# A change to a kernel

A Trainium2 kernel in raw Bass. Each change is traced through the code before it is run; then its result is given, and at the end why.

## The inputs

The reference program's inputs, by name, type and shape:

~~~text
x: float32 [128, 64, 128]
ctx_1024: float32 [128, 64, 128]
mask_1xS2_if1: int32 [1, 64]
L0_xattn_ln1_g: float32 [128]
L0_xattn_ln1_b: float32 [128]
L0_xattn_w_qkv: float32 [384, 128]
L0_xattn_w_prj1: float32 [128, 128]
L0_xattn_b_prj1: float32 [128]
L0_xattn_ln2_g: float32 [128]
L0_xattn_ln2_b: float32 [128]
L0_xattn_w_q: float32 [128, 128]
L0_xattn_w_kv: float32 [256, 128]
L0_xattn_w_prj2: float32 [128, 128]
L0_xattn_b_prj2: float32 [128]
L0_xattn_ln3_g: float32 [128]
L0_xattn_ln3_b: float32 [128]
L0_xattn_w_fc1: float32 [512, 128]
L0_xattn_b_fc1: float32 [512]
L0_xattn_w_fc2: float32 [128, 512]
L0_xattn_b_fc2: float32 [128]
L1_xattn_norm_w: float32 [128]
L1_xattn_Wq: float32 [128, 128]
L1_xattn_Wkv: float32 [256, 128]
L1_xattn_Wo: float32 [128, 128]
L2_xattn_Wqkv: float32 [128, 384]
L2_xattn_Wo1: float32 [128, 128]
L2_xattn_bo1: float32 [128]
L2_xattn_g1: float32 [128]
L2_xattn_b1: float32 [128]
L2_xattn_Wq: float32 [128, 128]
L2_xattn_Wk: float32 [128, 128]
L2_xattn_Wv: float32 [128, 128]
L2_xattn_Wo2: float32 [128, 128]
L2_xattn_bo2: float32 [128]
L2_xattn_g2: float32 [128]
L2_xattn_b2: float32 [128]
L2_xattn_W1: float32 [128, 512]
L2_xattn_bf1: float32 [512]
L2_xattn_W2: float32 [512, 128]
L2_xattn_bf2: float32 [128]
L2_xattn_g3: float32 [128]
L2_xattn_b3: float32 [128]
L3_xattn_Wqkv: float32 [128, 384]
L3_xattn_bqkv: float32 [384]
L3_xattn_Wos: float32 [128, 128]
L3_xattn_bos: float32 [128]
L3_xattn_Wq: float32 [128, 128]
L3_xattn_bq: float32 [128]
L3_xattn_Wkv: float32 [128, 256]
L3_xattn_bkv: float32 [256]
L3_xattn_Woc: float32 [128, 128]
L3_xattn_boc: float32 [128]
L3_xattn_W1: float32 [128, 512]
L3_xattn_b1: float32 [512]
L3_xattn_W2: float32 [512, 128]
L3_xattn_b2: float32 [128]
~~~

## The kernel

This version passes the check below. Parts that the changes do not touch are left out, as marked.

~~~python
from contextlib import ExitStack
import numpy as np
import concourse.bass as bass
from concourse import mybir
F32 = mybir.dt.float32
BF16 = mybir.dt.bfloat16
I32 = mybir.dt.int32
ALU = mybir.AluOpType
ACT = mybir.ActivationFunctionType
AX_X = mybir.AxisListType.X
P = 128
SEQS, LEN, DIM = 128, 64, 128
HEADS, HD = 16, 8
HID = 512
PAIRS = SEQS * LEN // P
STREAMS = 8
ROUNDS = PAIRS // STREAMS
LAYERS = 7
PER_ROUND = LAYERS * STREAMS
QUADS, SLOTS = 4, 4
HALVES = 2
HCH = HID // P
PRE = 2
UP, DOWN = 3, 5
SCALE = float(HD) ** -0.5
MASKED = -1e30
L0_SELF, L0_CROSS, L1_CROSS, L2_SELF, L2_CROSS, L3_SELF, L3_CROSS = range(LAYERS)
CROSS = {L0_CROSS, L1_CROSS, L2_CROSS, L3_CROSS}
PRE_NORM = {L0_SELF: 1e-5, L0_CROSS: 1e-5, L1_CROSS: 1e-6, L3_SELF: 1e-6, L3_CROSS: 1e-6}
POST_NORM = {L2_SELF: (0, 1e-5), L2_CROSS: (1, 1e-5)}
MLP = {L0_CROSS: 0, L2_CROSS: 1, L3_CROSS: 2}
# ... lines 32 to 34 left out
Q_BIAS = {L0_SELF, L0_CROSS, L3_SELF, L3_CROSS}
K_BIAS = {L0_SELF, L3_SELF, L3_CROSS}
MASK = {L0_SELF: 0, L2_SELF: 1, L2_CROSS: 2}
ROW_SCALE = {L2_SELF: 0, L2_CROSS: 1}
def layer_of(j):
    return (j % PER_ROUND) // STREAMS
# ... lines 41 to 51 left out
        self.sem = sem
# ... lines 53 to 55 left out
    def at(self, r, j, m=None):
        full, rest = divmod(j, PER_ROUND)
        before = full * self.round + sum(self.per_layer[layer_of(i)] for i in range(rest))
        return r * self.round + (before + (self.per_layer[layer_of(j)] if m is None else m))
def build(nc, a, out):
    ctx = ExitStack()
    with ctx:
        def sb(name, shape, dt=F32):
            return ctx.enter_context(nc.sbuf_tensor(name, shape, dt))
        def sem(name):
            return ctx.enter_context(nc.semaphore(name))
        def signal(name, per_layer=1):
# ... lines 68 to 74 stand in the diff
        w_q = sb("w_q", [P, LAYERS, DIM])
        w_k = sb("w_k", [P, LAYERS, DIM])
        w_v = sb("w_v", [P, LAYERS, DIM])
        w_o = sb("w_o", [P, LAYERS, DIM])
        w_q_rot = sb("w_q_rot", [P, DIM])
        w_k_rot = sb("w_k_rot", [P, DIM])
        w_1 = sb("w_1", [P, len(MLP), HID])
        w_2 = sb("w_2", [P, len(MLP), HCH, DIM])
        b_q = sb("b_q", [P, LAYERS])
        b_k = sb("b_k", [P, LAYERS])
        b_v = sb("b_v", [P, LAYERS])
# ... lines 86 to 92 left out
        mask_bias = sb("mask_bias", [P, 3, LEN], BF16)
        row_scale = sb("row_scale", [P, 2])
# ... lines 95 to 108 stand in the diff
        scaled_max = sb("scaled_max", [P, HALVES, 8])
        shifted = sb("shifted", [P, HALVES, 512])
        probs = sb("probs", [P, HALVES, 4, P])
        pv_sb = sb("pv_sb", [P, HALVES, P])
        recip = sb("recip", [P, HEADS])
# ... lines 114 to 125 stand in the diff
        ps_scores_t = bank("ps_scores_t")
        ps_post = bank("ps_post")
        ps_pre = bank("ps_pre")
        ps_q = bank("ps_q")
        ps_k = bank("ps_k")
# ... lines 131 to 135 left out
        setup_mem = sem("setup_mem")
# ... lines 137 to 139 left out
        x_loaded = [signal(f"x_loaded{s}") for s in range(STREAMS)]
        ctx_loaded = [signal(f"ctx_loaded{s}") for s in range(STREAMS)]
# ... lines 142 to 152 left out
        h_t_ready = signal("h_t_ready")
        ctx_t_ready = signal("ctx_t_ready", first)
        q_ready = signal("q_ready")
        k_ready = signal("k_ready")
# ... lines 157 to 165 left out
        mlp_post_steps = signal("mlp_post_steps", {n: 3 for n in MLP_POST_NORM})
# ... lines 167 to 173 stand in the diff
        mlp_t_copied = signal("mlp_t_copied", {n: 1 for n in MLP})
# ... lines 175 to 181 stand in the diff
        mlp_post_rstd = signal("mlp_post_rstd", {n: 4 for n in MLP_POST_NORM})
        post_x_ready = signal("post_x_ready", {n: 1 for n in POST_NORM})
        mlp_post_x_ready = signal("mlp_post_x_ready", {n: 1 for n in MLP_POST_NORM})
        h_ready = signal("h_ready", {n: 1 for n in PRE_NORM})
        mlp_h_ready = signal("mlp_h_ready", {n: 1 for n in MLP_PRE_NORM})
        pre_rstd = signal("pre_rstd", {n: 1 if n == L1_CROSS else 2 for n in PRE_NORM})
# ... lines 188 to 191 left out
        x_bias_ready = signal("x_bias_ready")
        mlp_x_bias_ready = signal("mlp_x_bias_ready", {n: 1 for n in MLP})
        x_dram = a["x"].rearrange("(n two) t c -> n (two t) c", two=2)
        ctx_dram = a["ctx_1024"].rearrange("(n two) t c -> n (two t) c", two=2)
# ... lines 196 to 204 left out
        def exists(r, j):
            return not isinstance(r, int) or 0 <= PER_ROUND * r + j < PER_ROUND * ROUNDS
# ... lines 207 to 210 left out
        def pre_source(j):
            return (x_in if layer_of(j) == L0_SELF else x)[:, j % STREAMS, :]
        def load_count(r, j):
# ... lines 214 to 219 stand in the diff
            return x_ready.sem, x_ready.at(r, j)
# ... lines 221 to 230 left out
        def col(name, lo=0):
            return a[name][lo:lo + P].unsqueeze(1)
# ... lines 233 to 236 left out
        loads = [
# ... lines 238 to 246 left out
            (vecs[:, 4:5], col("L0_xattn_ln3_g")), (vecs[:, 5:6], col("L0_xattn_ln3_b")),
            (vecs[:, 6:7], col("L1_xattn_norm_w")),
# ... lines 249 to 269 stand in the diff
            (b_2_rows[:, 0, :], row("L0_xattn_b_fc2")), (b_2_rows[:, 1, :], row("L2_xattn_bf2")),
# ... lines 271 to 280 left out
        def load_constants(eng, which):
            for n in range(which, N_LOADS, 3):
                done = (first_in_pool if n < N_FIRST else consts_in_pool) if which == 2 else \
                       (first_in if n < N_FIRST else consts_in)
                eng.dma_start(*loads[n]).then_inc(done, 16)
# ... lines 286 to 288 left out
            eng.wait_ge(first_in_pool, 16 * pool_first)
# ... lines 290 to 336 stand in the diff
                pool.wait_ge(setup_dve, SETUP_DVE)
# ... lines 338 to 342 left out
                def normalised(r, j, norm, src, rms=False):
                    b = j % 2
                    if not rms:
                        pool.tensor_tensor(norm.normed[:, b, :], src, norm.mean_var[:, b, 0:1]
                                           .to_broadcast([P, DIM]), ALU.subtract).then_inc(norm.root.sem, 1)
                        src = norm.normed[:, b, :]
                    pool.wait_ge(norm.root.sem, norm.root.at(r, j, 1 if rms else 2))
                    return pool.tensor_tensor(norm.normed[:, b, :], src, norm.rstd[:, b:b + 1]
                                              .to_broadcast([P, DIM]), ALU.mult)
                def pre_norm_end(r, j):
                    layer = layer_of(j)
                    if layer in PRE_NORM:
                        inverse_root(r, j, pre_norm)
                        normalised(r, j, pre_norm, pre_source(j), rms=layer == L1_CROSS) \
                            .then_inc(h_ready.sem, 1)
                def mlp_norm_end(r, j):
                    if layer_of(j) in MLP_PRE_NORM:
                        inverse_root(r, j, mlp_norm)
                        normalised(r, j, mlp_norm, x[:, j % STREAMS, :]).then_inc(mlp_h_ready.sem, 1)
                def post_norm_end(r, j, norm, which, ready):
# ... lines 363 to 366 left out
                    pool.tensor_tensor(norm.normed[:, b, :], norm.normed[:, b, :], post_g[:, g, :],
                                       ALU.mult).then_inc(norm.root.sem, 1)
                    pool.wait_ge(norm.root.sem, norm.root.at(r, j, 4))
                    pool.tensor_tensor(x[:, s, :], norm.normed[:, b, :], post_b[:, g, :],
                                       ALU.add).then_inc(ready.sem, 1)
# ... lines 372 to 377 left out
                def attention_bias(r, j):
                    layer, s = layer_of(j), j % STREAMS
                    if layer == L0_SELF:
                        pool.wait_ge(x_loaded[s].sem, load_count(r, j))
                        src = x_in
                        if not first_round(r, j):
                            pool.wait_ge(mlp_x_ready.sem, mlp_x_ready.at(r, j - STREAMS))
                    else:
                        done = last_x_signal(layer_of(j - STREAMS))
                        pool.wait_ge(done.sem, done.at(r, j - STREAMS))
                        src = x
                    pool.tensor_tensor(x_bias[:, s, :], src[:, s, :], b_o_rows[:, layer, :],
                                       ALU.add).then_inc(x_bias_ready.sem, 1)
                def mlp_bias(r, j):
                    layer, s = layer_of(j), j % STREAMS
                    done = attention_x_signal(layer)
# ... lines 394 to 396 left out
                def phase(r, j):
                    post = exists(r, j - 1)
                    up, down = has_mlp(r, j - UP), has_mlp(r, j - DOWN)
                    if down:
                        mlp_residual_end(r, j - DOWN)
                    if post:
                        residual_end(r, j - 1)
                    if up:
                        mlp_bias(r, j - UP)
                    if exists(r, j + 1):
                        attention_bias(r, j + 1)
                    if has_mlp(r, j - UP + 1):
                        mlp_norm_end(r, j - UP + 1)
                    if exists(r, j + PRE + 1):
                        pre_norm_end(r, j + PRE + 1)
                rounds(pool, phase)
            @block.scalar
            def _(act):
                load_constants(act, 1)
                wait_other_loads(act)
                act.wait_ge(setup_mem, N_MEM)
# ... lines 418 to 452 stand in the diff
                    nc.scalar.copy(pv_sb[:, :, :], ps_post[:, 0:256].rearrange("p (u t) -> p u t", u=2)) \
                        .then_inc(pv_copied.sem, 1)
                def copy_attn_t(r, j):
                    act.wait_ge(attn_t_ready.sem, attn_t_ready.at(r, j))
                    nc.scalar.copy(attn_t[:, :], ps_post[:, 0:P]).then_inc(attn_t_copied.sem, 1)
                def copy_mlp_t(r, j):
                    act.wait_ge(mlp_t_ready.sem, mlp_t_ready.at(r, j))
                    nc.scalar.copy(mlp_h_t[:, :], ps_pre[:, 0:P]).then_inc(mlp_t_copied.sem, 1)
                def gelus(r, j):
                    layer = layer_of(j)
                    act.wait_ge(hidden_ready.sem, hidden_ready.at(r, j))
                    for c in range(HCH):
                        ins = nc.scalar.activation(gelu[:, j % 2, c, :], ps_hidden[j % 2][:, c * P:(c + 1) * P], GELU[layer],
                                                   bias=b_1[:, MLP[layer], c:c + 1])
# ... lines 467 to 472 left out
                def phase(r, j):
                    core, post, pre = exists(r, j), exists(r, j - 1), exists(r, j + PRE)
                    up, odd = has_mlp(r, j - UP), (j - UP) % 2 == 1
                    if post:
                        copy_pv(r, j - 1)
                    if (j - 1 - UP) % 2 == 1 and has_mlp(r, j - 1 - UP):
                        gelus(r, j - 1 - UP)
                    if up:
                        copy_mlp_t(r, j - UP)
                    if pre:
                        copy_h_t(r, j + PRE)
                    if core:
                        exps(r, j, 0)
# ... lines 486 to 498 stand in the diff
            @block.tensor
            def _(pe):
# ... lines 501 to 505 left out
                for i, (n, vec) in enumerate(((0, 1), (1, 1), (2, 1), (3, 3), (4, 5), (5, 5), (6, 5), (7, 5))):
                    ins = nc.tensor.matmul(ps_q[:, i:i + 1], raw_t[:, n, :], vecs[:, vec:vec + 1],
                                           start=True, stop=True)
# ... lines 509 to 516 stand in the diff
                def bank_pre_free(r, j):
                    if exists(r, j - 1):
                        pe.wait_ge(v_ready_sb.sem, v_ready_sb.at(r, j - 1))
                    if has_mlp(r, j - PRE - UP):
                        pe.wait_ge(mlp_t_copied.sem, mlp_t_copied.at(r, j - PRE - UP))
                def pre_h(r, j):
                    layer, s = layer_of(j), j % STREAMS
                    if layer in PRE_NORM:
                        pe.wait_ge(h_ready.sem, h_ready.at(r, j))
                        src = pre_norm.normed[:, j % 2, :]
                    else:
                        done = last_x_signal(layer_of(j - STREAMS))
                        pe.wait_ge(done.sem, done.at(r, j - STREAMS))
                        src = x[:, s, :]
                    bank_pre_free(r, j)
                    nc.tensor.transpose(ps_pre[:, P:2 * P], src, ident[:, :]).then_inc(h_t_ready.sem, 1)
                    if layer == L0_SELF:
                        pe.wait_ge(ctx_loaded[s].sem, load_count(r, j))
                        pe.wait_ge(h_t_copied.sem, h_t_copied.at(r, j))
                        nc.tensor.transpose(ps_pre[:, 0:P], ctx_in[:, s, :], ident[:, :]) \
                            .then_inc(ctx_t_ready.sem, 1)
# ... lines 538 to 545 stand in the diff
                    if layer == L1_CROSS:
                        ins = nc.tensor.matmul(ps_q[:, P:2 * P], w_q_rot[:, :], tokens, start=True, stop=True)
                    ins.then_inc(q_ready.sem, 1)
                    if has_mlp(r, j - PRE - DOWN):
                        pe.wait_ge(*mlp_residual_read(r, j - PRE - DOWN))
# ... lines 551 to 553 left out
                    ins.then_inc(k_ready.sem, 1)
                def pre_v(r, j):
                    layer, s = layer_of(j), j % STREAMS
# ... lines 557 to 572 stand in the diff
                    for u in range(HALVES):
# ... lines 574 to 580 stand in the diff
                        for u in range(HALVES):
# ... lines 582 to 624 left out
                def mlp_turn(r, j):
                    layer, s = layer_of(j), j % STREAMS
                    if layer in MLP_PRE_NORM:
                        pe.wait_ge(mlp_h_ready.sem, mlp_h_ready.at(r, j))
                        src = mlp_norm.normed[:, j % 2, :]
                    else:
                        done = attention_x_signal(layer)
                        pe.wait_ge(done.sem, done.at(r, j))
                        src = x[:, s, :]
                    last_v = latest(r, j + UP + PRE - 1)
                    pe.wait_ge(v_ready_sb.sem, v_ready_sb.at(r, last_v))
                    nc.tensor.transpose(ps_pre[:, 0:P], src, ident[:, :]).then_inc(mlp_t_ready.sem, 1)
# ... lines 637 to 646 left out
                    ins.then_inc(hidden_ready.sem, 1)
# ... lines 648 to 654 stand in the diff
                        ins = nc.tensor.matmul(ps_k[:, 256:384], gelu[:, j % 2, c, :], w_2[:, MLP[layer_of(j)], c, :],
                                               start=c == 0, stop=c == HCH - 1)
                    ins.then_inc(mlp_y_ready.sem, 1)
                def phase(r, j):
                    core, post, pre = exists(r, j), exists(r, j - 1), exists(r, j + PRE)
                    up, down, odd = has_mlp(r, j - UP), has_mlp(r, j - DOWN), (j - UP) % 2 == 1
                    if core:
                        scores(r, j, 0)
                    if post:
                        values(r, j - 1, 0)
                        values(r, j - 1, 1)
                    if core:
                        scores(r, j, 1)
                    if up:
                        mlp_turn(r, j - UP)
                    if post:
                        pv_t(r, j - 1)
                    if down:
                        mlp_down(r, j - DOWN)
                    if pre:
                        pre_h(r, j + PRE)
                    if up and not odd:
                        mlp_up(r, j - UP)
                    if core:
                        transposes(r, j, 0)
                    if post:
                        attn_turn(r, j - 1)
                    if pre:
                        pre_qk(r, j + PRE)
                        pre_v(r, j + PRE)
                    if post:
                        project(r, j - 1)
                    if core:
                        transposes(r, j, 1)
                    if up and odd:
                        mlp_up(r, j - UP)
                rounds(pe, phase)
            @block.vector
            def _(dve):
                v = nc.vector
# ... lines 695 to 700 stand in the diff
                done = [0]
                def step(ins):
                    done[0] += 1
                    ins.then_inc(setup_dve, 1)
# ... lines 705 to 717 stand in the diff
                step(v.tensor_copy(b_q[:, 0:1], ps_q[:, 0:1]))
# ... lines 719 to 723 left out
                for i, layer in enumerate((0, 5, 6)):
# ... lines 725 to 734 stand in the diff
                settle()
# ... lines 736 to 743 left out
                for i, src in enumerate((valid, mask_f)):
# ... lines 745 to 750 stand in the diff
                assert done[0] == SETUP_DVE, done[0]
                settle()
                def norm_begin(r, j, norm, src, eps, at=0, rms=False):
# ... lines 754 to 759 left out
                    if rms:
                        v.scalar_tensor_tensor(out=norm.mean_sq[:, b:b + 1], in0=norm.mean_var[:, b, 0:1],
                                               scalar=norm.mean_var[:, b, 0:1], in1=var,
                                               op0=ALU.mult, op1=ALU.add).then_inc(norm.steps.sem, 1)
# ... lines 764 to 770 left out
                def pre_norm_begin(r, j):
# ... lines 772 to 774 left out
                    if layer == L0_SELF:
                        dve.wait_ge(x_loaded[s].sem, load_count(r, j))
                    else:
                        before = last_x_signal(layer_of(j - STREAMS))
                        dve.wait_ge(before.sem, before.at(r, j - STREAMS))
                    norm_begin(r, j, pre_norm, pre_source(j), PRE_NORM[layer], rms=layer == L1_CROSS)
                def mlp_norm_begin(r, j):
# ... lines 782 to 816 stand in the diff
                    heads = ps_scores[u][:, :].rearrange("p (h k) -> p h k", k=LEN)
                    dst = shifted[:, u, :].rearrange("p (h k) -> p h k", k=LEN)
# ... lines 819 to 821 left out
                    if layer in ROW_SCALE:
                        scale = row_scale[:, ROW_SCALE[layer]:ROW_SCALE[layer] + 1]
                        v.tensor_scalar(scaled_max[:, u, :], row_max[:, u, :], scale, None,
                                        ALU.mult).then_inc(max_done.sem, 1)
                        dve.wait_ge(max_done.sem, max_done.at(r, j, per_half * u + 2))
                        ins = v.scalar_tensor_tensor(
# ... lines 828 to 830 left out
                    else:
                        ins = v.tensor_tensor(dst, heads, row_max[:, u, :].unsqueeze(2)
# ... lines 833 to 843 left out
                def residual(r, j):
# ... lines 845 to 850 left out
                    v.tensor_tensor(x[:, s, :], ps_post[:, P:2 * P], x_bias[:, s, :],
                                    ALU.add).then_inc(after.sem, 1)
                    if layer in POST_NORM:
                        post_norm_begin(r, j, post_norm, POST_NORM[layer])
                def mlp_residual(r, j):
# ... lines 856 to 859 left out
                    v.tensor_tensor(x[:, s, :], ps_k[:, 256:384], x_bias[:, s, :],
                                    ALU.add).then_inc(after.sem, 1)
                    if layer in MLP_POST_NORM:
                        post_norm_begin(r, j, mlp_post_norm, MLP_POST_NORM[layer])
                def phase(r, j):
                    core, post, pre = exists(r, j), exists(r, j - 1), exists(r, j + PRE)
                    down = has_mlp(r, j - DOWN)
                    if core:
                        shift(r, j, 0)
                    if post:
                        normalise(r, j - 1)
                    if core:
                        shift(r, j, 1)
# ... lines 873 to 879 stand in the diff
                        mlp_norm_begin(r, j - UP + 1)
                    if exists(r, j + PRE + 1):
                        pre_norm_begin(r, j + PRE + 1)
# ... lines 883 to 897 stand in the diff
    }
# ... lines 899 to 912 left out
~~~

## The check

Each version is built for the chip and then run in the instruction-level simulator with its race detector on. The run must end, and the outputs must be finite and agree with the reference within bounds. A version can fail by a data race, a semaphore race, a deadlock, NaN or inf, wrong values, a read of memory that it has not written, or a refusal by the build. The simulator fills memory that was never written with NaN and refuses most reads of bytes that still belong to an earlier tile.

## Change 1, to the kernel above

~~~diff
--- before.py
+++ after.py
@@ -68,7 +68,6 @@
             return Signal(sem(name), per_layer)
         ident = sb("ident", [P, P])
         ident_bf = sb("ident_bf", [P, P], BF16)
-        slot_mask = sb("slot_mask", [P, SLOTS])
         causal = sb("causal", [P, LEN])
         rope_cos = sb("rope_cos", [P, LEN])
         rope_sin = sb("rope_sin", [P, LEN])
@@ -95,14 +94,17 @@
         raw = sb("raw", [P, 20, DIM])
         raw_t = sb("raw_t", [P, 8, DIM])
         vecs = sb("vecs", [P, 8])
+        natural = sb("natural", [P, 12, DIM])
+        natural_b = sb("natural_b", [P, 4])
+        order = sb("order", [P, P])
         b_v_wide = sb("b_v_wide", [P, 3, P])
         valid = sb("valid", [P, LEN])
         x_in = sb("x_in", [P, STREAMS, DIM])
         ctx_in = sb("ctx_in", [P, STREAMS, DIM])
         x = sb("x", [P, STREAMS, DIM])
         x_bias = sb("x_bias", [P, STREAMS, DIM])
-        ctx_t = sb("ctx_t", [P, STREAMS, 2, 2, LEN])
-        q_rows = sb("q_rows", [P, STREAMS, P])
+        ctx_t = sb("ctx_t", [P, STREAMS, P])
+        qk_rows = sb("qk_rows", [P, STREAMS, 2, P])
         k_slots = sb("k_slots", [P, STREAMS, SLOTS, P])
         v_ones = sb("v_ones", [P, STREAMS, 2, HEADS // 2, 32])
         row_max = sb("row_max", [P, HALVES, 8])
@@ -114,12 +116,11 @@
         attn = sb("attn", [P, DIM])
         attn_t = sb("attn_t", [P, P])
         minus_half = sb("minus_half", [P, 1])
-        h_t = sb("h_t", [P, 2, 2, LEN])
+        h_t = sb("h_t", [P, P])
         mlp_h_t = sb("mlp_h_t", [P, P])
         gelu = sb("gelu", [P, 2, HCH, P])
         rope_a = sb("rope_a", [P, 2, P])
         rope_b = sb("rope_b", [P, 2, P])
-        rope_qk = sb("rope_qk", [P, 2, P])
         def bank(name):
             return ctx.enter_context(nc.psum_tensor(name, [P, 512], F32))
         ps_scores = [bank("ps_scores0"), bank("ps_scores1")]
@@ -167,7 +168,7 @@
         pre_steps = signal("pre_steps", {n: 3 if n == L1_CROSS else 2 for n in PRE_NORM})
         rope_steps = signal("rope_steps", {L1_CROSS: 4})
         rope_ready = signal("rope_ready", {L1_CROSS: 1})
-        k_slots_ready = signal("k_slots_ready")
+        k_landed = [sem("k_landed0"), sem("k_landed1")]
         probs_ready = signal("probs_ready", HALVES)
         pv_copied = signal("pv_copied")
         attn_t_copied = signal("attn_t_copied")
@@ -175,7 +176,8 @@
         gelu_ready = signal("gelu_ready", {n: 1 for n in MLP})
         h_t_copied = signal("h_t_copied")
         ctx_t_copied = signal("ctx_t_copied", first)
-        q_rows_ready = signal("q_rows_ready")
+        q_rows_ready = signal("q_rows_ready", {n: 1 for n in range(LAYERS) if n != L1_CROSS})
+        k_rows_ready = signal("k_rows_ready", {n: 1 for n in range(LAYERS) if n != L1_CROSS})
         v_ready_sb = signal("v_ready_sb")
         post_rstd = signal("post_rstd", {n: 4 for n in POST_NORM})
         mlp_rstd = signal("mlp_rstd", {n: 2 for n in MLP_PRE_NORM})
@@ -214,6 +216,8 @@
             return r * 16 + (16 * (j // PER_ROUND) + 16)
         def first_round(r, j):
             return isinstance(r, int) and PER_ROUND * r + j < STREAMS
+        def landed(r, j, dmas):
+            return r * (PER_ROUND // 2 * 16 * dmas) + 16 * dmas * (j // 2 + 1)
         def residual_read(r, j):
             if layer_of(j) in POST_NORM:
                 return post_steps.sem, post_steps.at(r, j, 1)
@@ -249,21 +253,21 @@
         ]
         N_FIRST = len(loads)
         loads += [
-            (slot_mask[:, :], a["c_slot"]), (causal[:, :], a["c_causal"]),
+            (order[:, :], a["c_order"]), (causal[:, :], a["c_causal"]),
             (rope_cos[:, :], a["c_cos"]), (rope_sin[:, :], a["c_sin"]),
-            (w_q[:, 3, :], a["L2_xattn_Wqkv"][:, 0:128]), (w_k[:, 3, :], a["L2_xattn_Wqkv"][:, 128:256]),
-            (w_v[:, 3, :], a["L2_xattn_Wqkv"][:, 256:384]), (w_o[:, 3, :], a["L2_xattn_Wo1"]),
-            (w_q[:, 4, :], a["L2_xattn_Wq"]), (w_k[:, 4, :], a["L2_xattn_Wk"]),
-            (w_v[:, 4, :], a["L2_xattn_Wv"]), (w_o[:, 4, :], a["L2_xattn_Wo2"]),
-            (w_q[:, 5, :], a["L3_xattn_Wqkv"][:, 0:128]), (w_k[:, 5, :], a["L3_xattn_Wqkv"][:, 128:256]),
-            (w_v[:, 5, :], a["L3_xattn_Wqkv"][:, 256:384]), (w_o[:, 5, :], a["L3_xattn_Wos"]),
-            (w_q[:, 6, :], a["L3_xattn_Wq"]), (w_k[:, 6, :], a["L3_xattn_Wkv"][:, 0:128]),
-            (w_v[:, 6, :], a["L3_xattn_Wkv"][:, 128:256]), (w_o[:, 6, :], a["L3_xattn_Woc"]),
+            (natural[:, 0, :], a["L2_xattn_Wqkv"][:, 0:128]), (natural[:, 1, :], a["L2_xattn_Wqkv"][:, 128:256]),
+            (natural[:, 8, :], a["L2_xattn_Wqkv"][:, 256:384]), (w_o[:, 3, :], a["L2_xattn_Wo1"]),
+            (natural[:, 2, :], a["L2_xattn_Wq"]), (natural[:, 3, :], a["L2_xattn_Wk"]),
+            (natural[:, 9, :], a["L2_xattn_Wv"]), (w_o[:, 4, :], a["L2_xattn_Wo2"]),
+            (natural[:, 4, :], a["L3_xattn_Wqkv"][:, 0:128]), (natural[:, 5, :], a["L3_xattn_Wqkv"][:, 128:256]),
+            (natural[:, 10, :], a["L3_xattn_Wqkv"][:, 256:384]), (w_o[:, 5, :], a["L3_xattn_Wos"]),
+            (natural[:, 6, :], a["L3_xattn_Wq"]), (natural[:, 7, :], a["L3_xattn_Wkv"][:, 0:128]),
+            (natural[:, 11, :], a["L3_xattn_Wkv"][:, 128:256]), (w_o[:, 6, :], a["L3_xattn_Woc"]),
             (w_1[:, 1, :], a["L2_xattn_W1"]), (w_1[:, 2, :], a["L3_xattn_W1"]),
             (w_2[:, 1, :, :], chunks("L2_xattn_W2", 4)), (w_2[:, 2, :, :], chunks("L3_xattn_W2", 4)),
-            (b_q[:, 5:6], col("L3_xattn_bqkv")), (b_k[:, 5:6], col("L3_xattn_bqkv", 128)),
-            (b_v[:, 5:6], col("L3_xattn_bqkv", 256)), (b_q[:, 6:7], col("L3_xattn_bq")),
-            (b_k[:, 6:7], col("L3_xattn_bkv")), (b_v[:, 6:7], col("L3_xattn_bkv", 128)),
+            (natural_b[:, 0:1], col("L3_xattn_bqkv")), (natural_b[:, 1:2], col("L3_xattn_bqkv", 128)),
+            (b_v[:, 5:6], col("L3_xattn_bqkv", 256)), (natural_b[:, 2:3], col("L3_xattn_bq")),
+            (natural_b[:, 3:4], col("L3_xattn_bkv")), (b_v[:, 6:7], col("L3_xattn_bkv", 128)),
             (b_o_rows[:, 0, :], row("L0_xattn_b_prj1")), (b_o_rows[:, 1, :], row("L0_xattn_b_prj2")),
             (b_o_rows[:, 3, :], row("L2_xattn_bo1")), (b_o_rows[:, 4, :], row("L2_xattn_bo2")),
             (b_o_rows[:, 5, :], row("L3_xattn_bos")), (b_o_rows[:, 6, :], row("L3_xattn_boc")),
@@ -290,47 +294,77 @@
         def wait_other_loads(eng):
             eng.wait_ge(consts_in, 16 * (N_LOADS - N_FIRST - (pool_all - pool_first)))
             eng.wait_ge(consts_in_pool, 16 * (pool_all - pool_first))
-        scaled_to = [(w_q[:, 0, :], 0), (w_k[:, 0, :], 0), (w_v[:, 0, :], 0), (w_q[:, 1, :], 2)] + \
-                    [(w_1[:, 0, c * P:(c + 1) * P], 4) for c in range(HCH)] + [(w_q[:, 2, :], 6)]
-        copied_to = [w_o[:, 0, :], w_o[:, 1, :], w_k[:, 1, :], w_v[:, 1, :], w_k[:, 2, :], w_v[:, 2, :],
+        def by_row(cols):
+            return cols.rearrange("p (g d n) -> p g n d", n=SLOTS, d=HD)
+        def by_head(cols):
+            return cols.rearrange("p (g n d) -> p g n d", n=SLOTS, d=HD)
+        def by_parity(cols):
+            return cols.rearrange("p (e h d) -> p h e d", e=2, d=HD)
+        def by_pair(cols):
+            return cols.rearrange("p (h e d) -> p h e d", e=2, d=HD)
+        scaled_to = [(by_row(w_q[:, 0, :]), 0), (by_row(w_k[:, 0, :]), 0), (by_parity(w_v[:, 0, :]), 0),
+                     (by_row(w_q[:, 1, :]), 2)] + \
+                    [(w_1[:, 0, c * P:(c + 1) * P], 4) for c in range(HCH)] + [(by_row(w_q[:, 2, :]), 6)]
+        copied_to = [w_o[:, 0, :], w_o[:, 1, :], by_row(w_k[:, 1, :]), by_parity(w_v[:, 1, :]), by_row(w_k[:, 2, :]),
+                     by_parity(w_v[:, 2, :]),
                      w_o[:, 2, :]] + [w_2[:, 0, c, :] for c in range(HCH)]
         setup_banks = [ps_scores[0], ps_scores[1], ps_scores_t, ps_post, ps_pre]
         def setup_psum(n):
             return setup_banks[n // 4][:, (n % 4) * P:(n % 4 + 1) * P]
-        N_MEM = 7
+        N_MEM = 9
         STORED_0 = 1
         with nc.Block() as block:
             @block.sync
             def _(sp):
                 load_constants(sp, 0)
-                def load(n, s):
+                def load(n, s, r=None):
+                    by_register = not isinstance(n, int)
+                    if r is not None:
+                        sp.wait_ge(x_bias_ready.sem, x_bias_ready.at(r, s))
                     sp.dma_start(x_in[:, s, :], x_dram[bass.ds(n, 1), :, :].rearrange("n p c -> (n p) c")
-                                 if not isinstance(n, int) else x_dram[n]).then_inc(x_loaded[s].sem, 16)
+                                 if by_register else x_dram[n]).then_inc(x_loaded[s].sem, 16)
+                    if r is not None:
+                        sp.wait_ge(ctx_t_ready.sem, ctx_t_ready.at(r, s))
                     sp.dma_start(ctx_in[:, s, :], ctx_dram[bass.ds(n, 1), :, :].rearrange("n p c -> (n p) c")
-                                 if not isinstance(n, int) else ctx_dram[n]).then_inc(ctx_loaded[s].sem, 16)
+                                 if by_register else ctx_dram[n]).then_inc(ctx_loaded[s].sem, 16)
                 def store(r, n, s):
                     sp.wait_ge(mlp_x_ready.sem, mlp_x_ready.at(r, PER_ROUND - STREAMS + s))
                     sp.dma_start(out_dram[bass.ds(n, 1), :, :].rearrange("n p c -> (n p) c")
                                  if not isinstance(n, int) else out_dram[n], x[:, s, :]).then_inc(stored[s].sem, 16)
+                def spread_k(r, j):
+                    layer, s = layer_of(j), j % STREAMS
+                    if layer == L1_CROSS:
+                        sp.wait_ge(rope_ready.sem, rope_ready.at(r, j))
+                    else:
+                        sp.wait_ge(k_rows_ready.sem, k_rows_ready.at(r, j))
+                    for slot in range(SLOTS):
+                        sp.dma_start(k_slots[slot:P:SLOTS, s, slot, :],
+                                     qk_rows[slot:P:SLOTS, s, 1, :]).then_inc(k_landed[j % 2], 16)
                 for s in range(STREAMS):
                     load(s, s)
+                def phase(r, j, pair=None):
+                    if exists(r, j + PRE):
+                        spread_k(r, j + PRE)
+                    s = j - STREAMS
+                    if 0 <= s < STREAMS and pair is not None:
+                        load(pair[STREAMS + s], s, r)
+                    s = j - (PER_ROUND - STREAMS) - DOWN - 1
+                    if 0 <= s < STREAMS:
+                        store(r, PAIRS - STREAMS + s if pair is None else pair[s], s)
+                for j in range(-PRE - 1, STREAMS - 1):
+                    phase(0, j)
                 with sp.Fori(0, ROUNDS - 1) as r:
                     pair = [sp.snap(STREAMS * r + k) for k in range(2 * STREAMS)]
-                    sp.wait_ge(h_ready.sem, h_ready.at(r, STREAMS - 1))
-                    sp.wait_ge(x_bias_ready.sem, x_bias_ready.at(r, STREAMS - 1))
-                    sp.wait_ge(ctx_t_ready.sem, ctx_t_ready.at(r, STREAMS - 1))
-                    for s in range(STREAMS):
-                        load(pair[STREAMS + s], s)
-                    for s in range(STREAMS):
-                        store(r, pair[s], s)
-                for s in range(STREAMS):
-                    store(ROUNDS - 1, PAIRS - STREAMS + s, s)
+                    for j in range(STREAMS - 1, STREAMS - 1 + PER_ROUND):
+                        phase(r, j, pair)
+                for j in range(STREAMS - 1, PER_ROUND + STREAMS - 1):
+                    phase(ROUNDS - 1, j)
                 for s in range(STREAMS):
                     sp.wait_ge(stored[s].sem, 16 * ROUNDS + STORED_0)
             @block.gpsimd
             def _(pool):
                 load_constants(pool, 2)
-                pool.memset(v_ones[:, :, :, :, 0:16], 0.0).then_inc(setup_mem, 1)
+                pool.memset(k_slots[:, :, :, :], 0.0).then_inc(setup_mem, 1)
                 pool.memset(b_o_rows[:, L1_CROSS, :], 0.0).then_inc(setup_mem, 1)
                 pool.memset(minus_half[:, :], -0.5).then_inc(setup_mem, 1)
                 wait_other_loads(pool)
@@ -418,35 +452,29 @@
                 act.wait_ge(setup_dve, SETUP_DVE)
                 def copy_h_t(r, j):
                     act.wait_ge(h_t_ready.sem, h_t_ready.at(r, j))
-                    nc.scalar.copy(h_t[:, :, :, :], ps_pre[:, P:2 * P].rearrange("p (b t) -> p b t", b=2)
-                                   .unsqueeze(2).to_broadcast([P, 2, 2, LEN])).then_inc(h_t_copied.sem, 1)
+                    nc.scalar.copy(h_t[:, :], ps_pre[:, P:2 * P]).then_inc(h_t_copied.sem, 1)
                     if layer_of(j) == L0_SELF:
                         act.wait_ge(ctx_t_ready.sem, ctx_t_ready.at(r, j))
-                        nc.scalar.copy(ctx_t[:, j % STREAMS, :, :, :], ps_pre[:, 0:P]
-                                       .rearrange("p (b t) -> p b t", b=2).unsqueeze(2)
-                                       .to_broadcast([P, 2, 2, LEN])).then_inc(ctx_t_copied.sem, 1)
-                def copy_q(r, j):
-                    layer, s = layer_of(j), j % STREAMS
-                    if layer == L1_CROSS:
-                        act.wait_ge(rope_ready.sem, rope_ready.at(r, j))
-                        src = rope_qk[:, 0, :]
+                        nc.scalar.copy(ctx_t[:, j % STREAMS, :], ps_pre[:, 0:P]).then_inc(ctx_t_copied.sem, 1)
+                def copy_rows(r, j, which, ready, src, has_bias, bias, done):
+                    layer, s = layer_of(j), j % STREAMS
+                    act.wait_ge(ready.sem, ready.at(r, j))
+                    if has_bias:
+                        ins = nc.scalar.activation(qk_rows[:, s, which, :], src, ACT.Identity,
+                                                   bias=bias[:, layer:layer + 1])
                     else:
-                        act.wait_ge(q_ready.sem, q_ready.at(r, j))
-                        src = ps_q[:, 0:P]
-                    if layer in Q_BIAS:
-                        ins = nc.scalar.activation(q_rows[:, s, :], src, ACT.Identity,
-                                                   bias=b_q[:, layer:layer + 1])
-                    else:
-                        ins = nc.scalar.copy(q_rows[:, s, :], src)
-                    ins.then_inc(q_rows_ready.sem, 1)
+                        ins = nc.scalar.copy(qk_rows[:, s, which, :], src)
+                    ins.then_inc(done.sem, 1)
+                def copy_qk(r, j):
+                    copy_rows(r, j, 0, q_ready, ps_q[:, 0:P], layer_of(j) in Q_BIAS, b_q, q_rows_ready)
+                    copy_rows(r, j, 1, k_ready, ps_k[:, 0:P], layer_of(j) in K_BIAS, b_k, k_rows_ready)
                 def copy_v(r, j):
                     s = j % STREAMS
                     act.wait_ge(v_ready.sem, v_ready.at(r, j))
                     for e in range(2):
                         rows = slice(64 * e, 64 * e + 64)
-                        ins = nc.scalar.copy(
-                            v_ones[rows, s, :, :, HD * e:HD * e + HD].rearrange("p b h d -> p (b h) d"),
-                            ps_pre[rows, 256:512].rearrange("p (bh e d) -> p bh e d", e=2, d=HD)[:, :, e, :])
+                        ins = nc.scalar.copy(v_ones[rows, s, :, :, HD * e:HD * e + HD],
+                                             ps_pre[rows, 256:384].rearrange("p (b h d) -> p b h d", b=2, d=HD))
                     ins.then_inc(v_ready_sb.sem, 1)
                 def copy_pv(r, j):
                     act.wait_ge(pv_ready.sem, pv_ready.at(r, j))
@@ -486,13 +514,11 @@
                     if post:
                         copy_attn_t(r, j - 1)
                     if pre and layer_of(j + PRE) != L1_CROSS:
-                        copy_q(r, j + PRE)
+                        copy_qk(r, j + PRE)
                     if pre:
                         copy_v(r, j + PRE)
                     if core:
                         exps(r, j, 1)
-                    if pre and layer_of(j + PRE) == L1_CROSS:
-                        copy_q(r, j + PRE)
                     if up and odd:
                         gelus(r, j - UP - 1)
                 rounds(act, phase)
@@ -509,8 +535,9 @@
                 ins.then_inc(setup_pe, 1)
                 pe.wait_ge(setup_dve, SETUP_WIDE)
                 for i, layer in enumerate((0, 5, 6)):
-                    ins = nc.tensor.matmul(ps_k[:, i * P:(i + 1) * P], b_v_wide[:, i, :], w_o[:, layer, :],
-                                           start=True, stop=True)
+                    nc.tensor.matmul(ps_k[:, i * P:(i + 1) * P], b_v_wide[:, i, :], w_o[:, layer, :],
+                                     start=True, stop=True)
+                ins = nc.tensor.matmul(ps_k[:, 384:388], order[:, :], natural_b[:, :], start=True, stop=True)
                 ins.then_inc(setup_pe, 1)
                 pe.wait_ge(setup_dve, SETUP_DVE)
                 pe.wait_ge(setup_mem, N_MEM)
@@ -538,8 +565,8 @@
                 def pre_qk(r, j):
                     layer, s = layer_of(j), j % STREAMS
                     pe.wait_ge(h_t_copied.sem, h_t_copied.at(r, j))
-                    tokens = h_t[:, :, 0, :]
-                    kv_tokens = ctx_t[:, s, :, 0, :] if layer in CROSS else tokens
+                    tokens = h_t[:, :]
+                    kv_tokens = ctx_t[:, s, :] if layer in CROSS else tokens
                     if (j - PRE - 1 - UP) % 2 == 1 and has_mlp(r, j - PRE - 1 - UP):
                         pe.wait_ge(gelu_ready.sem, gelu_ready.at(r, j - PRE - 1 - UP))
                     ins = nc.tensor.matmul(ps_q[:, 0:P], w_q[:, layer, :], tokens, start=True, stop=True)
@@ -557,16 +584,19 @@
                     if layer == L0_SELF:
                         pe.wait_ge(ctx_t_copied.sem, ctx_t_copied.at(r, j))
                     for b in range(2):
-                        src = ctx_t[:, s, b, :, :] if layer in CROSS else h_t[:, b, :, :]
-                        ins = nc.tensor.matmul(ps_pre[:, 256 + b * P:256 + (b + 1) * P],
-                                               src.rearrange("p k t -> p (k t)"), w_v[:, layer, :],
-                                               start=True, stop=True)
+                        src = (ctx_t[:, s, :] if layer in CROSS else h_t[:, :])[:, 64 * b:64 * b + 64]
+                        for e in range(2):
+                            ins = nc.tensor.matmul(ps_pre[64 * e:64 * e + 64, 256 + 64 * b:256 + 64 * b + 64],
+                                                   src, w_v[:, layer, 64 * e:64 * e + 64], start=True, stop=True)
                     ins.then_inc(v_ready.sem, 1)
                 def scores(r, j, w):
                     layer, s = layer_of(j), j % STREAMS
                     if w == 0:
-                        pe.wait_ge(q_rows_ready.sem, q_rows_ready.at(r, j))
-                        pe.wait_ge(k_slots_ready.sem, k_slots_ready.at(r, j))
+                        if layer == L1_CROSS:
+                            pe.wait_ge(rope_ready.sem, rope_ready.at(r, j))
+                        else:
+                            pe.wait_ge(q_rows_ready.sem, q_rows_ready.at(r, j))
+                        pe.wait_ge(k_landed[j % 2], landed(r, j, SLOTS))
                     else:
                         pe.wait_ge(scores_begun.sem, scores_begun.at(r, j))
                     cols = slice(w * 256, w * 256 + 256)
@@ -574,7 +604,7 @@
                         rows = slice(32 * (2 * u + w), 32 * (2 * u + w) + 32)
                         for b in range(2):
                             ins = nc.tensor.matmul(ps_scores[u][64 * b:64 * b + 64, cols],
-                                                   q_rows[rows, s, 64 * b:64 * b + 64],
+                                                   qk_rows[rows, s, 0, 64 * b:64 * b + 64],
                                                    k_slots[rows, s, :, 64 * b:64 * b + 64],
                                                    start=True, stop=layer not in MASK)
                     if layer in MASK:
@@ -648,7 +678,8 @@
                 def mlp_down(r, j):
                     pe.wait_ge(gelu_ready.sem, gelu_ready.at(r, j))
                     last_k = latest(r, j + DOWN + PRE - 1)
-                    pe.wait_ge(k_slots_ready.sem, k_slots_ready.at(r, last_k))
+                    k_read = rope_ready if layer_of(last_k) == L1_CROSS else k_rows_ready
+                    pe.wait_ge(k_read.sem, k_read.at(r, last_k))
                     if not exists(r, j + DOWN + PRE - 1) and has_mlp(r, j - 1):
                         pe.wait_ge(*mlp_residual_read(r, j - 1))
                     for c in range(HCH):
@@ -695,6 +726,7 @@
                 for rows, one, zero in ((slice(0, 64), 16, 24), (slice(64, 128), 24, 16)):
                     v.memset(v_ones[rows, :, :, :, one:one + HD], 1.0).then_inc(setup_mem, 1)
                     v.memset(v_ones[rows, :, :, :, zero:zero + HD], 0.0).then_inc(setup_mem, 1)
+                    v.memset(v_ones[rows, :, :, :, 24 - one:32 - one], 0.0).then_inc(setup_mem, 1)
                 wait_first_loads(dve)
                 for s in range(STREAMS):
                     v.memset(x[:, s, 0:1], 0.0).then_inc(stored[s].sem, STORED_0)
@@ -705,13 +737,18 @@
                 def settle():
                     dve.wait_ge(setup_dve, done[0])
                 dve.wait_ge(setup_pe, 1)
+                def like(dst, src):
+                    if len(dst.shape) == 2:
+                        return src
+                    return by_pair(src) if dst.shape[2] == 2 else by_head(src)
                 for n in range(8):
-                    step(v.tensor_copy(raw_t[:, n, :], setup_psum(n)))
+                    dst = by_row(raw_t[:, n, :]) if n in (0, 1, 3) else raw_t[:, n, :]
+                    step(v.tensor_copy(dst, like(dst, setup_psum(n))))
                 assert done[0] == SETUP_RAW_T
                 for n, (dst, vec) in enumerate(scaled_to):
-                    step(v.tensor_scalar(dst, setup_psum(n), vecs[:, vec:vec + 1], None, ALU.mult))
+                    step(v.tensor_scalar(dst, like(dst, setup_psum(n)), vecs[:, vec:vec + 1], None, ALU.mult))
                 for n, dst in enumerate(copied_to):
-                    step(v.tensor_copy(dst, setup_psum(len(scaled_to) + n)))
+                    step(v.tensor_copy(dst, like(dst, setup_psum(len(scaled_to) + n))))
                 dve.wait_ge(setup_pe, 2)
                 wait_other_loads(dve)
                 dve.wait_ge(setup_mem, N_MEM)
@@ -725,10 +762,15 @@
                     step(v.tensor_copy(b_v_wide[:, i, :], b_v[:, layer:layer + 1].to_broadcast([P, P])))
                 assert done[0] == SETUP_WIDE
                 for w, w_rot in ((w_q, w_q_rot), (w_k, w_k_rot)):
-                    src = w[:, L1_CROSS, :].rearrange("p (h a d) -> p h a d", a=2, d=HD // 2)
-                    dst = w_rot[:, :].rearrange("p (h a d) -> p h a d", a=2, d=HD // 2)
+                    src = w[:, L1_CROSS, :].rearrange("p (g a x) -> p g a x", a=2, x=SLOTS * HD // 2)
+                    dst = w_rot[:, :].rearrange("p (g a x) -> p g a x", a=2, x=SLOTS * HD // 2)
                     step(v.tensor_scalar(dst[:, :, 0, :], src[:, :, 1, :], -1.0, None, ALU.mult))
                     step(v.tensor_copy(dst[:, :, 1, :], src[:, :, 0, :]))
+                for i in range(4):
+                    step(v.tensor_copy(by_parity(w_v[:, 3 + i, :]), by_pair(natural[:, 8 + i, :])))
+                for i in range(8):
+                    w = w_k if i % 2 else w_q
+                    step(v.tensor_copy(by_row(w[:, 3 + i // 2, :]), by_head(natural[:, i, :])))
                 step(v.tensor_copy(ident_bf[:, :], ident[:, :]))
                 step(v.tensor_copy(mask_f[:, :], mask_int[:, :]))
                 step(v.tensor_scalar(mask_bias[:, 0, :], causal[:, :], -1.0, -MASKED, ALU.add, ALU.mult))
@@ -745,6 +787,8 @@
                     step(v.tensor_scalar(mask_bias[:, 1 + i, :], src[:, :], row_scale[:, i:i + 1], None,
                                          ALU.mult))
                 dve.wait_ge(setup_pe, 3)
+                step(v.tensor_copy(b_q[:, 5:7], ps_k[:, 384:388:2]))
+                step(v.tensor_copy(b_k[:, 5:7], ps_k[:, 385:388:2]))
                 for i, layer in enumerate((0, 5, 6)):
                     step(v.tensor_tensor(b_o_rows[:, layer, :], ps_k[:, i * P:(i + 1) * P],
                                          b_o_rows[:, layer, :], ALU.add))
@@ -782,35 +826,23 @@
                     if layer_of(j) in MLP_PRE_NORM:
                         dve.wait_ge(x_ready.sem, x_ready.at(r, j))
                         norm_begin(r, j, mlp_norm, x[:, j % STREAMS, :], MLP_PRE_NORM[layer_of(j)])
-                def pre_k(r, j):
-                    layer, s = layer_of(j), j % STREAMS
-                    mask = slot_mask[:, :].unsqueeze(2).to_broadcast([P, SLOTS, P])
+                def pre_rope(r, j):
+                    if layer_of(j) != L1_CROSS:
+                        return
                     dve.wait_ge(k_ready.sem, k_ready.at(r, j))
-                    src = ps_k[:, 0:P]
-                    if layer == L1_CROSS:
-                        dve.wait_ge(q_ready.sem, q_ready.at(r, j))
-                        cos = rope_cos[:, :].unsqueeze(1).to_broadcast([P, 2, LEN])
-                        sin = rope_sin[:, :].unsqueeze(1).to_broadcast([P, 2, LEN])
-                        def two(t):
-                            return t.rearrange("p (b t) -> p b t", b=2)
-                        for i, ps in enumerate((ps_q, ps_k)):
-                            v.tensor_tensor(two(rope_a[:, i, :]), two(ps[:, 0:P]), cos,
-                                            ALU.mult).then_inc(rope_steps.sem, 1)
-                            v.tensor_tensor(two(rope_b[:, i, :]), two(ps[:, P:2 * P]), sin,
-                                            ALU.mult).then_inc(rope_steps.sem, 1)
-                        dve.wait_ge(rope_steps.sem, rope_steps.at(r, j))
-                        v.tensor_tensor(rope_qk[:, :, :], rope_a[:, :, :], rope_b[:, :, :],
-                                        ALU.add).then_inc(rope_ready.sem, 1)
-                        dve.wait_ge(rope_ready.sem, rope_ready.at(r, j))
-                        src = rope_qk[:, 1, :]
-                    src = src.unsqueeze(1).to_broadcast([P, SLOTS, P])
-                    if layer in K_BIAS:
-                        ins = v.scalar_tensor_tensor(out=k_slots[:, s, :, :], in0=src,
-                                                     scalar=b_k[:, layer:layer + 1], in1=mask,
-                                                     op0=ALU.add, op1=ALU.mult)
-                    else:
-                        ins = v.tensor_tensor(k_slots[:, s, :, :], src, mask, ALU.mult)
-                    ins.then_inc(k_slots_ready.sem, 1)
+                    dve.wait_ge(q_ready.sem, q_ready.at(r, j))
+                    cos = rope_cos[:, :].unsqueeze(1).to_broadcast([P, 2, LEN])
+                    sin = rope_sin[:, :].unsqueeze(1).to_broadcast([P, 2, LEN])
+                    def two(t):
+                        return t.rearrange("p (b t) -> p b t", b=2)
+                    for i, ps in enumerate((ps_q, ps_k)):
+                        v.tensor_tensor(two(rope_a[:, i, :]), two(ps[:, 0:P]), cos,
+                                        ALU.mult).then_inc(rope_steps.sem, 1)
+                        v.tensor_tensor(two(rope_b[:, i, :]), two(ps[:, P:2 * P]), sin,
+                                        ALU.mult).then_inc(rope_steps.sem, 1)
+                    dve.wait_ge(rope_steps.sem, rope_steps.at(r, j))
+                    v.tensor_tensor(qk_rows[:, j % STREAMS, :, :], rope_a[:, :, :], rope_b[:, :, :],
+                                    ALU.add).then_inc(rope_ready.sem, 1)
                 def shift(r, j, u):
                     layer = layer_of(j)
                     per_half = 2 if layer in ROW_SCALE else 1
@@ -873,7 +905,7 @@
                     if down:
                         mlp_residual(r, j - DOWN)
                     if pre:
-                        pre_k(r, j + PRE)
+                        pre_rope(r, j + PRE)
                     if post:
                         residual(r, j - 1)
                     if has_mlp(r, j - UP + 1):
@@ -883,15 +915,16 @@
                 rounds(dve, phase)
 SETUP_RAW_T = 8
 SETUP_WIDE = SETUP_RAW_T + 9 + 11 + 5 + 3
-SETUP_DVE = SETUP_WIDE + 4 + 4 + 6 + 3
+SETUP_DVE = SETUP_WIDE + 4 + 12 + 4 + 6 + 2 + 3
 def constants():
     c = np.arange(P)
+    row_of = c // (SLOTS * HD) * (SLOTS * HD) + c % HD * SLOTS + c // HD % SLOTS
     half = HD // 2
     inv_freq = (np.float32(1.0) / np.float32(10000.0) ** (np.arange(half, dtype=np.float32) / np.float32(half))).astype(np.float32)
-    angle = (np.arange(LEN, dtype=np.float32)[None, :] * inv_freq[(c % half)][:, None]).astype(np.float32)
+    angle = (np.arange(LEN, dtype=np.float32)[None, :] * inv_freq[(c // SLOTS % half)][:, None]).astype(np.float32)
     return {
         "c_ident": np.eye(P, dtype=np.float32),
-        "c_slot": ((c[:, None] // HD) % SLOTS == np.arange(SLOTS)[None, :]).astype(np.float32),
+        "c_order": (row_of[:, None] == c[None, :]).astype(np.float32),
         "c_causal": ((c[:, None] % LEN) >= np.arange(LEN)[None, :]).astype(np.float32),
         "c_cos": np.cos(angle).astype(np.float32),
         "c_sin": np.sin(angle).astype(np.float32),
~~~

### Trace

1. Hunks in diff order.
- Buffers: `slot_mask` and `rope_qk` go. `natural`, `natural_b`, `order` come. `ctx_t` and `h_t` lose duplicates. `q_rows` becomes `qk_rows[P,8,2,P]`.
- Semaphores: `k_slots_ready` becomes `k_landed[2]`; `k_rows_ready` is new; `q_rows_ready` loses L1_CROSS. `landed` is new.
- Loads: L2/L3 q, k, v weights go to `natural`, four biases to `natural_b`. The list keeps its length.
- Setup: column reorderings, `N_MEM` 7 to 9, `SETUP_DVE` +14.
- SP: phased; `spread_k` issues four DMAs; loads and stores interleave.
- ACT: copies q and k from `ps_q`, `ps_k`; L1 `copy_q` is gone; `copy_v` reads 256:384.
- PE: order matmul, V in two column halves, new score waits, new `mlp_down` wait.
- DVE: v_ones memsets, reordering copies, `pre_rope`; host constants.

2. Head layout. `by_row` puts (g,n,d) at 32g+4d+n and `by_head` reads 32g+8n+d. Slot n is therefore row%4, which matches `k_slots[slot:P:SLOTS, s, slot, :]` and `qk_rows[slot:P:SLOTS, s, 1, :]`. A score matmul takes 32 rows, four heads, and 4x64=256 columns; other slots' rows must be zero. Pool's `memset(k_slots...)` supplies that. It precedes every DMA, because SP waits for `k_rows_ready`, and ACT passed `act.wait_ge(setup_mem, N_MEM)` first. Off-slot rows are never written later.

3. Do the biases follow? The raw_t copies for n in (0,1,3) are reordered, so `raw_t.T @ vec` yields L0 q, k and L0_CROSS q biases in row order. For L3, `c_order[i,row_of[i]]=1`, so order.T @ natural_b is permuted. Columns 384 and 386 go to `b_q[:,5:7]`, 385 and 387 to `b_k`. V bias stays natural and feeds natural `w_o`. PE reads order and natural_b after SETUP_WIDE, which DVE reaches after `wait_other_loads(dve)`.

4. Rope. In a 32-row group d=0..3 occupies 16 rows, and `x=SLOTS*HD//2`=16 swaps just those halves. The angle index `c // SLOTS % half` is d%4. This agrees with the old result per head.

5. V. `by_parity` stores head 2h+e at 64e+8h. PE writes `ps_pre[64e:64e+64, 256+64b:...]`: tokens by (h,d). `copy_v` reads rows e, columns (b,h,d), into `8e:8e+8`. Zeros: rows 0:64 have one=16, giving 8:16; rows 64:128 have one=24, giving 0:8. Every one of the 32 columns is then written. Output starts at partition 0 or 64, legal column tiles. Each `start=True` clears bits in its own quadrants, and nothing in this bank is mid-accumulation.

6. Counts. setup_mem: pool 3 + DVE 6 = 9. DVE steps: added 4+8=12 and 2, as in the constant. `setup_pe` third increment is now on the order matmul. Space grows 6144+16+512+4096-4096-512-16-1024 = 5120 bytes; the visible large buffers come to roughly 125 KiB, far below 208 KiB.

7. Is `k_landed` raced between j and j+2? Wait value is 64*(j//2+1): j=0 64, j=2 128, j=55 on sem 1 1792, j=56 on sem 0 64*29=1856; with r=1, j=8: 1792+320=2112, and r=0, j=64: 64*33=2112. DMAs for j+2 need `k_ready(j+2)`, issued by PE in phase j after `scores(r,j,0)` waited for landed(j). So all four DMAs of j have finished before one of j+2 starts. The Trainium skill's DMA page warns of sharing a semaphore between DMAs in flight; here only the full 64 is awaited, and no later group is in flight.

8. Reuse of `k_slots` and `qk_rows` at j+8. Writers follow `k_ready(j+8)`, after scores(j) on PE, which in turn followed landed(j). PE matmuls complete in order by the TensorE page. Both the DMA's source read and the matmul reads are finished.

9. SP loop. Prologue j=-3..6 spreads k 0..8; loop j=7..62 spreads 9..64; the next round starts at 65. The last round stops by `exists` at 55. Loads occur at j=8..15, stores at j=54..61, all in range. Store s waits for mlp_x_ready(48+s), made in phase 53+s, needing spreads only to 53+s; 56+s are already issued. No cycle there.

10. Dropped `h_ready` wait before reloading x_in. At SP phase s+8, `spread_k(s+10)` has waited on a chain through PE, which waited for h_ready(s) and then ran pre_qk. That covers DVE's and Pool's norm reads; `x_bias_ready` covers the bias read, `ctx_t_ready` the ctx read.

11. ps_k bank. ACT now reads `ps_k[:,0:P]`. pre_qk(j+2) first waits for the mlp_residual read of j-5, so DVE is out. The next mlp_down waits for `k_read` at j+2. Without an MLP, pre_qk(j+3) waits for `h_t_copied(j+3)`, later than copy_qk(j+2) in ACT's strict FIFO. For L1 the readers are on DVE, so that argument fails.

12. Removed L1 `copy_q` carried a rope_ready wait into ACT's order. Can pre_qk overwrite ps_q or ps_k under rope? For 23 after rope 22: h_ready(23) comes from DVE `pre_norm_begin(23)`, after pre_rope(22). For 24 (L2_SELF, no pre-norm) after rope 23: PE phase 22 runs `attn_turn(r, 21)` first, fed by DVE normalise(21) of phase 22, behind pre_rope(23). `dve.wait_ge(rope_steps...)` makes all PSUM reads complete before DVE goes on. Ordered.

13. Odd `mlp_up`. The gelu_ready wait in pre_qk suggests that ps_hidden[1] is ps_q. For L1 items 16, 18, 20, the odd mlp_up ends the phase, and its waits are in left-out, unchanged lines. If they use q_rows_ready, the L1 wait is now empty; if rope_ready, it holds. Undecided, not charged.

14. Does ACT waiting for k_ready block? k waits for DVE mlp_residual(j-5), which needs gelus run in phase j-1 and scores(j,1), already issued. ACT's `exps(r,j,1)` is not needed. Rope_a reuse: the same in-order DVE queue, with k_ready(j+1) behind later DVE work by step 12's chain.

15. Weighing: no printed line gives a fault. The riskiest new access is the DMA into k_slots, closed by `pe.wait_ge(k_landed[j % 2], landed(r, j, SLOTS))` before pre_qk(j+2). The remaining doubt is step 13, which would be a race on ps_q. The forecast is a pass.

Verdict before the run: it passes the check (chance of passing: 70 in 100).

### Result

The version failed with a data race.

~~~text
RaceCondition: Single-core race (core 0)
WRITE(pre_mean_var) without proper synchronization with prior op READ(pre_mean_var) which is Pool instruction #35, but this WRITE is only synchronized with Pool instructions through #32.
Prior Instruction I-998 :  PL TensorTensor out=[dt.float32@pre_normed_set:[[256, 128], [1, 128]]] in=[dt.float32@x_in_set:[[1024, 128], [1, 128]], dt.float32@pre_mean_var_set:[[4, 128], [0, 128]]] op=AluOpType.subtract  update:S[pre_rstd]++1
Current Instruction I-14243 : DVE BNStatsAggregate out=[dt.float32@pre_mean_var_set:[[4, 128], [1, 2]]] in=[dt.float32@pre_stats_set:[[12, 128], [1, 6]]]  update:S[pre_steps]++1
~~~

## Trying a fix

DVE's BNStatsAggregate rewrites `pre_mean_var` while Pool #35, `normalised`'s subtract, may still read it; DVE knows Pool only through #32. In phase j DVE begins item j+3, reusing item j+1's buffer. Old `pre_k` waited for `k_ready(j+2)`; `pre_rope` returns before that wait outside L1_CROSS. `shift(j)` proves only `h_ready(j)`. In phase -1 no shift runs, so Pool's `normed` write for item 2 is also unordered with PE's transpose of item 0. The repair must prove both reads of j-2: `h_t_ready(j-2)` does, whereas `h_ready` covers only Pool. L1's `copy_q` likewise gave up its `rope_ready` wait: if odd `mlp_up` writes `ps_q` behind `q_rows_ready`, as is likely, it needs `rope_ready` directly.

~~~diff
--- before.py
+++ after.py
@@ -719,4 +719,6 @@
                         transposes(r, j, 1)
                     if up and odd:
+                        if layer_of(j + PRE) == L1_CROSS:
+                            pe.wait_ge(rope_ready.sem, rope_ready.at(r, j + PRE))
                         mlp_up(r, j - UP)
                 rounds(pe, phase)
@@ -822,4 +824,6 @@
                         before = last_x_signal(layer_of(j - STREAMS))
                         dve.wait_ge(before.sem, before.at(r, j - STREAMS))
+                    if exists(r, j - 2):
+                        dve.wait_ge(h_t_ready.sem, h_t_ready.at(r, j - 2))
                     norm_begin(r, j, pre_norm, pre_source(j), PRE_NORM[layer], rms=layer == L1_CROSS)
                 def mlp_norm_begin(r, j):
~~~

`h_t_ready(j-2)` follows Pool's `h_ready` and PE's read, so it closes both buffer reuses. PE issues it one phase earlier than DVE needs it, and old `k_ready` was stronger, so no cycle appears. The rope wait follows that item's q and k matmuls and DVE's earlier inputs. No semaphore, count or space is added. The remaining risk is another ordering that `pre_k` or `copy_q` supplied in left-out lines. Chance of passing: 80 in 100.

The patched version passed the check.

The pass confirms the ordering on the two-slot buffers; the patched version was not run on a chip. The `h_t_ready` wait cures the fault, though in phase -1 it holds item 2's statistics for PE's transpose. Waiting for `k_ready` before `pre_rope`'s early return would also do. "`shift(j)` proves only `h_ready(j)`" is false: PE waits for h_ready(j+1) in phase j-1, before scores(j). The `rope_ready` hunk guesses at left-out lines and was not tested alone.

## Why change 1 failed

The rule is the skill's overview page: engines are independent, and only semaphores order one against another. Order can pass through a third engine, and from phase 0 it does: `pre_h` of item j+1 stands in PE's queue before `scores(r, j, 0)`, so `shift(r, j, 0)` puts DVE behind both the Pool and the PE reads of that item.

Phase -1 has no such path. `exists(r, j)` is false for the core there, and `pre_norm_begin` for item 2 has only x_loaded[2] ahead of it in the printed lines. It is the one phase in which a slot is reused before `shift` runs; phases -3 and -2 fill the two slots for the first time. Before the change, `pre_k` for item 1 stood there and waited for its `k_ready`.

On a chip. It could normalise item 0 with item 2's mean; how often is not run.

The trace in hindsight. No step visited the removed `pre_k` as a wait. Step 1 noted only that `pre_rope` appears; the unconditional `k_ready` wait that DVE made in every `pre` phase was not listed.

Steps 11, 12 and 14 followed PSUM and rope buffers. Step 10 treated `h_ready(s)` as protection for `x_in` and never asked about the two-slot `mean_var` and `normed`, whose index `b = j % 2` is printed. Running DVE phases -3, -2 and -1 by hand would have shown three `pre_norm_begin` calls with no printed wait on Pool or PE between them.

Step 15 is false where it says that no printed line gives a fault and that step 13 is the remaining doubt: the early return in `pre_rope` and the two-slot index were both printed. It gave the DMA into `k_slots` as the riskiest access; that one was ordered. Step 13's doubt about odd `mlp_up` stays open: the patched version adds a wait there, so its pass does not show whether one was missing. Step 8 is inexact for the q half of `qk_rows`: outside L1_CROSS its writer waits only for `q_ready(j+8)`, which still follows scores(j) in PE's queue, so its conclusion holds. The counts in steps 6, 7 and 9 recount correctly.

To carry over. When work moves off an engine, list the waits it made there and check every buffer whose reuse they ordered, whether that engine writes it later or another engine does behind its signals. Do this first for the pipeline's opening phases, where the consumers' waits do not yet run.
